# A change to a kernel

A Trainium2 kernel in raw Bass. Each change is traced through the code before it is run; then its result is given, and at the end why.

## The inputs

From the reference program:

~~~python
kernel_name = 'mk_decoder_preln_d1_seqx_r8_d09ab9'
~~~

The reference program's inputs, by name, type and shape:

~~~text
x: float32 [32, 64, 256]
ctx_512: float32 [32, 64, 64]
L0_attn_ln_q_g: float32 [256]
L0_attn_ln_q_b: float32 [256]
L0_attn_Wq: float32 [256, 256]
L0_attn_bq: float32 [256]
L0_attn_ln_kv_g: float32 [256]
L0_attn_ln_kv_b: float32 [256]
L0_attn_Wkv: float32 [256, 512]
L0_attn_bkv: float32 [512]
L0_attn_ln_h_g: float32 [16]
L0_attn_ln_h_b: float32 [16]
L0_attn_Wo: float32 [256, 256]
L0_attn_bo: float32 [256]
L0_xattn_Wq: float32 [2048, 256]
L0_xattn_w_kc_q: float32 [16, 128, 192]
L0_xattn_w_kc_kv: float32 [16, 128, 64]
L0_xattn_W_qr: float32 [16, 192, 64]
L0_xattn_W_kr: float32 [16, 64, 64]
L0_xattn_Wo: float32 [256, 2048]
L0_ffn_Wr: float32 [256, 8]
L0_ffn_Wg: float32 [8, 256, 256]
L0_ffn_Wu: float32 [8, 256, 256]
L0_ffn_Wd: float32 [8, 256, 256]
~~~

## The kernel

This version passes the check below. Parts that the changes do not touch are left out, as marked.

~~~python
from contextlib import ExitStack
import numpy as np
import concourse.bass as bass
from concourse import mybir
F32 = mybir.dt.float32
F32R = mybir.dt.float32r
I32 = mybir.dt.int32
ALU = mybir.AluOpType
ACT = mybir.ActivationFunctionType
AX = mybir.AxisListType.X
EPS = 1e-5
B, S, D = 32, 64, 256
P = 128
NT = B * S // P
KD = D // P
H, HD = 16, 16
NP = H // 2
VW = 2 * HD + 2
XH, XK, XC, XQ = 16, 128, 64, 192
HQ = XQ // 2
E, F = 8, 256
KF = F // P
def constants():
# ... lines 24 to 46 left out
    sel = np.zeros((P, 4, P))
# ... lines 48 to 53 left out
    c["before"] = np.tile((i[None, :] < i[:, None]).astype(np.float64).reshape(1, -1), (P, 1))
    c["power"] = np.tile(np.array([[-0.5, -0.5, 0.5, 0.5] + [-0.5] * 32]), (P, 1))
    return {k: np.ascontiguousarray(v, dtype=np.float32) for k, v in c.items()}
class Waits:
    def __init__(self, engine):
        self.engine, self.passed = engine, {}
    def wait_ge(self, sem, n):
        if n > self.passed.get(sem.name, 0):
            self.engine.wait_ge(sem, n)
            self.passed[sem.name] = n
class Space:
    def __init__(self, nc, start):
        self.nc, self.at = nc, start
    def __call__(self, name, shape, dt=F32):
        t = self.nc.alloc_sbuf_tensor_at(name, shape, dt, offset=self.at)
        self.at += (4 * int(np.prod(shape[1:])) + 31) // 32 * 32
        assert self.at <= 229300, (name, self.at)
# ... lines 71 to 96 left out
def decoder(nc, a, const_dram, const_at, out):
    with ExitStack() as ctx:
        ctx.enter_context(nc.allow_non_contiguous_dma(reason="small parameter vectors"))
        sem = lambda name: ctx.enter_context(nc.semaphore(name))
        bank = [ctx.enter_context(nc.psum_tensor(f"bank{i}", [P, 512], F32)) for i in range(8)]
        keep = Space(nc, 16512)
        x = keep("x", [P, NT * D])
        cst = keep("cst", [P, const_at["_"]])
        C = lambda name: cst[:, const_at[name][0]:const_at[name][1]]
        sel = keep("sel", [16, 4, P], F32R)
        stat = keep("stat", [P, 4, 6])
        mv = keep("mv", [P, 4, 2])
        rstd = keep("rstd", [P, 4])
        small = keep("small", [P, 4])
        top = keep("top", [P, 4])
# ... lines 112 to 117 stand in the diff
        ihl = keep("ihl", [P, 16], F32R)
        invT = keep("invT", [16, P], F32R)
        ssb = [keep(f"ssb{i}", [P, 512]) for i in range(2)]
        ex = [keep(f"ex{i}", [P, 512]) for i in range(2)]
        xhat = keep("xhat", [P, 4, D])
        xth = keep("xth", [P, KD, 512], F32R)
        xtl = keep("xtl", [P, KD, 512], F32R)
        ident = C("ident")
        s1 = Space(nc, keep.at)
        yr = [Space(nc, s1.at)("yr0", [P, 2, 512])]
        w1 = s1("w1", [P, KD, 3 * D])
        w1h, w1l = s1("w1h", [P, KD, 3 * D], F32R), s1("w1l", [P, KD, 3 * D], F32R)
# ... lines 130 to 147 left out
        kept_at = s1.at
        wo1 = s1("wo1", [P, KD, D])
        borow = s1("borow", [P, D])
        qT = [s1(f"qT{i}", [P, 2, 256]) for i in range(2)]
        kbd = [s1(f"kbd{i}", [P, 2, 4, P]) for i in range(2)]
        vbd = [s1(f"vbd{i}", [P, 4, NP * VW]) for i in range(2)]
# ... lines 154 to 156 left out
        w2 = Space(nc, keep.at)
        wbh = w2("wbh", [P, KD, 2, XH * HQ], F32R)
        wbl = w2("wbl", [P, KD, 2, XH * HQ], F32R)
        assert w2.at <= kept_at
        wqk = w2("wqk", [P, 4, 2, 3, P])
        w2.at = max(w2.at, keep.at + 4 * 4 * E * KD * F)
# ... lines 163 to 180 left out
        rotated_at = a2.at
        m4 = [[a2(f"m{i}_{n}", [P, 512]) for n in range(4)] for i in range(2)]
        rope = [[a2(f"r{i}_{n}", [P, 512]) for n in range(2)] for i in range(6)]
        queries_at = a2.at
        qc = a2("qc", [P, NP, 512])
        rd = [a2(f"rd{i}", [P, 512]) for i in range(2)]
        s3 = Space(nc, keep.at)
        wgh, wgl = s3("wgh", [P, E, KD, F], F32R), s3("wgl", [P, E, KD, F], F32R)
        wuh, wul = s3("wuh", [P, E, KD, F], F32R), s3("wul", [P, E, KD, F], F32R)
        assert s3.at <= w2.at - 4 * NP * D
        s4 = Space(nc, w2.at)
# ... lines 192 to 197 left out
        assert s4.at <= third
# ... lines 199 to 202 left out
        s5 = Space(nc, max(s4.at, rotated_at))
        raw = [s5(f"raw{i}", [P, 3, KD, F]) for i in range(3)]
        assert s5.at <= queries_at
        wdh, wdl = s5("wdh", [P, E, KF, D], F32R), s5("wdl", [P, E, KF, D], F32R)
        d_cst, d_x0, d_x1, d_w1, d_ln = sem("d_cst"), sem("d_x0"), sem("d_x1"), sem("d_w1"), sem("d_ln")
        d_brow, d_hcol, d_wo1, d_stage = sem("d_brow"), sem("d_hcol"), sem("d_wo1"), sem("d_stage")
        d_ctx, d_wr, d_out = sem("d_ctx"), sem("d_wr"), sem("d_out")
        d_raw = [sem(f"d_raw{i}") for i in range(3)]
        s_phase = sem("phase")
        s_sel, s_zero, s_ones = sem("sel_made"), sem("vbd_zero"), sem("vbd_ones")
        s_bwide, s_w1, s_kcol, s_bias, s_crow, s_csplit = (
            sem("bwide_made"), sem("w1_split"), sem("kcol_made"), sem("bias_rows"), sem("crow_made"), sem("crow_split"))
        s_w1h, s_crh = sem("w1_high"), sem("crow_high")
        s_cvps, s_cvT, s_obps, s_borow = sem("value_bias_T"), sem("cvT_made"), sem("out_bias"), sem("borow_made")
        s_stat, s_mv, s_var, s_top, s_rstd, s_xhat = (
            sem("stat"), sem("mv"), sem("var"), sem("top"), sem("rstd"), sem("xhat"))
        s_xhatT, s_xth, s_xtl, s_hrow = sem("xhatT"), sem("xth"), sem("xtl"), sem("hrow")
        s_qk, s_qkb, s_p2, s_p3, s_p01, s_rotg, s_rotv = (
            sem("qk"), sem("qkb"), sem("p2"), sem("p3"), sem("p01"), sem("rot_g"), sem("rot_v"))
# ... lines 222 to 230 stand in the diff
            sem("keysT_ps"), sem("keysT"), sem("fold_ps"), sem("fold_high"), sem("fold_low"), sem("woT_ps"), sem("woT_a"), sem("woT_v"))
        c_wqk0, c_fps, c_fb = sem("wqk_zero"), sem("fold2_ps"), sem("fold2")
        c_kvc, c_kvt, c_kvr, c_kvbd, c_kvTp, c_kvT = (
            sem("kv_c"), sem("kvt"), sem("kvr"), sem("kvbd"), sem("kvbdT_ps"), sem("kvbdT"))
        c_stat, c_mv, c_var, c_rstd, c_xhat, c_xhatT, c_xth, c_xtl = (
            sem("c_stat"), sem("c_mv"), sem("c_var"), sem("c_rstd"), sem("c_xhat"), sem("c_xhatT"), sem("c_xth"), sem("c_xtl"))
        c_proj, c_rm, c_ropeG, c_ropeV, c_lat, c_qb = (
            sem("c_proj"), sem("c_rm"), sem("c_ropeG"), sem("c_ropeV"), sem("c_lat"), sem("c_qb"))
        c_S, c_ssb, c_ssbT, c_maxs, c_mh, c_ml, c_maxTT, c_maxT, c_shift, c_ex = (
            sem("c_S"), sem("c_ssb"), sem("c_ssbT"), sem("c_maxs"), sem("c_mhigh"), sem("c_mlow"), sem("c_maxTT"), sem("c_maxT"),
            sem("c_shift"), sem("c_ex"))
        c_sums, c_inv, c_ih, c_il, c_ctxv, c_invTT, c_invT, c_spread, c_rd, c_cn, c_co, c_xc = (
            sem("c_sums"), sem("c_inv"), sem("c_ihigh"), sem("c_ilow"), sem("c_ctxv"), sem("c_invTT"), sem("c_invT"),
            sem("c_spread"), sem("c_rd"), sem("c_norm"), sem("c_out"), sem("c_x"))
        e_hi, e_we, e_wd, e_wrh, e_wrl = sem("e_whigh"), sem("e_we"), sem("e_wd"), sem("e_wrh"), sem("e_wrl")
        e_log, e_emax, e_elog, e_exp, e_cmpa, e_cmpb, e_rank, e_top2, e_esum, e_ew = (
            sem("e_logits"), sem("e_emax"), sem("e_elog"), sem("e_exp"), sem("e_cmpa"), sem("e_cmpb"), sem("e_rank"),
            sem("e_top2"), sem("e_esum"), sem("e_ew"))
        e_proj, e_silu, e_gu, e_hh, e_hlG, e_hlV, e_down, e_acc = (
            sem("e_proj"), sem("e_silu"), sem("e_gu"), sem("e_hhigh"), sem("e_hlowG"), sem("e_hlowV"), sem("e_down"), sem("e_acc"))
        def mm(e, o, l, r, start, stop):
            return e.matmul(o, l, r, start=start, stop=stop, skip_group_check=True)
        def mm3(e, o, lh, ll, rh, rl, start, stop):
            mm(e, o, lh, rh, start, False)
            mm(e, o, lh, rl, False, False)
            return mm(e, o, ll, rh, False, stop)
        def transposes(e, pairs):
            for o, i in pairs:
                last = e.transpose(o, i, ident)
            return last
        tile = lambda t, n=1: x[:, t * D:(t + n) * D]
        x3 = x[:, :].rearrange("p (t d) -> p t d", d=D)
        half_cols = lambda c: slice(256 * (c % 2), 256 * (c % 2) + 256)
        cols = lambda c, t: slice(256 * (c % 2) + t * P, 256 * (c % 2) + (t + 1) * P)
        wide = lambda v: v[:, :].rearrange("p (h o) -> p h o", o=1).broadcast_to([P, 64, HD])
        qk_pair = qkb[:, :, :].rearrange("p t (h f two) -> p (t h) f two", f=8, two=2)
        qk_even, qk_odd = qk_pair[:, :, :, 0], qk_pair[:, :, :, 1]
        rot_c = C("rotc").rearrange("p (o f) -> p o f", o=1).broadcast_to([P, 64, 8])
        rot_s = C("rots").rearrange("p (o f) -> p o f", o=1).broadcast_to([P, 64, 8])
# ... lines 270 to 276 stand in the diff
        heads = lambda v: v.rearrange("p (n w) -> p n w", w=VW)
        wqk_rows = {(0, 0): [(0, 96)], (1, 0): [(96, 128)], (1, 1): [(0, 64)], (2, 1): [(64, 128)],
                    (2, 2): [(0, 32)], (3, 2): [(32, 64), (64, 128)]}
        ON_V = (1, 4, 7, 10, 11)
        def on_v(n):
            return sum(q <= n for q in ON_V)
        def wait_rope(w, blk, n):
            if n in ON_V:
                w.wait_ge(c_ropeV, 5 * blk + on_v(n))
            else:
                w.wait_ge(c_ropeG, 7 * blk + n + 1 - on_v(n))
        def wait_rope_free(w, blk, n):
            if n >= 0:
                wait_rope(w, blk, n)
            elif blk:
                wait_rope(w, blk - 1, n + 12)
# ... lines 293 to 345 stand in the diff
                    transposes(e, [(bank[0][:, k * 256 + t * P:k * 256 + (t + 1) * P], an[:, t, k * P:(k + 1) * P])
                                   for k in range(KD) for t in range(2)]).then_inc(s_anT, 1)
                elif s == 4:
                    w.wait_ge(s_aT, c + 1)
                    w.wait_ge(d_wo1, 16)
                    w.wait_ge(s_qkb, min(2 * c + 6, 16))
                    w.wait_ge(s_resid, c)
                    if c >= 6:
                        w.wait_ge(s_fold, 6 if c == 6 else 16)
                    for t in range(2):
                        for k in range(KD):
                            last = mm(e, bank[2][:, t * 256:(t + 1) * 256], aT[:, k, t * P:(t + 1) * P], wo1[:, k, :], k == 0, k == KD - 1)
                    last.then_inc(s_po, 1)
            def normed_T(c, s):
                if s == 1:
# ... lines 361 to 363 left out
                    w.wait_ge(s_keys, 2 * c - 2)
                    transposes(e, [(bank[0][:, k * 256 + t * P:k * 256 + (t + 1) * P], xhat[:, t, k * P:(k + 1) * P])
                                   for k in range(KD) for t in range(2)]).then_inc(s_xhatT, 1)
            def project_rotate(c, s):
                if s in (5, 7):
# ... lines 369 to 382 left out
                    mm(e, o[:, :], onesr[0:1, :], crh[0:1, :], False, False)
                    mm(e, o[:, :], onesr[0:1, :], crl[0:1, :], False, True).then_inc(s_qk, 1)
            def head_norm(c, s):
# ... lines 386 to 395 left out
                elif s in (6, 7):
# ... lines 397 to 401 left out
                    else:
                        w.wait_ge(s_keys, 2 * c + 1)
# ... lines 404 to 443 left out
            def outputs_T(g):
# ... lines 445 to 449 left out
                w.wait_ge(s_ex, 32)
# ... lines 451 to 517 left out
            def latents(blk, g, pair):
                n = 8 * blk + 2 * g + pair
                wait_rope(w, blk, 3 * g + pair + 1)
                wait_rope(w, blk, 3 * g + pair)
# ... lines 522 to 536 left out
            def cross_scores(blk, b):
# ... lines 538 to 542 left out
                mm(e, bank[2 + b % 2][:, :], kvbdT[:, b, :], qc[:, :, b * 64:(b + 1) * 64], True, True).then_inc(c_S, 1)
            def scores_T(blk, b):
# ... lines 545 to 547 left out
                transposes(e, [(bank[6][:, q * P:(q + 1) * P], ssb[b % 2][:, q * P:(q + 1) * P]) for q in range(4)]).then_inc(c_ssbT, 1)
# ... lines 549 to 555 left out
            def max_T(blk, b):
# ... lines 557 to 561 left out
                e.transpose(mrow_cross, mhl[:, :].bitcast(F32), ident).then_inc(c_maxTT, 1)
            def shift(blk, b):
# ... lines 564 to 567 left out
            def contexts(blk, b):
# ... lines 569 to 571 left out
                mm(e, bank[b % 2][:, :], kvbd[:, b, :], ex[b % 2][:, :], True, True).then_inc(c_ctxv, 1)
            def spread_a(blk, b):
                i = 8 * blk + b
                w.wait_ge(c_il, i + 1)
                e.transpose(bank[4][0:16, 0:P], ihl[:, :].bitcast(F32), ident).then_inc(c_invTT, 1)
# ... lines 577 to 606 left out
            def norm_T(blk, m):
                k, half = divmod(m, 2)
# ... lines 609 to 613 left out
                transposes(e, [(bank[7][:, 256 + t * P:256 + (t + 1) * P], xhat[:, 2 * half + t, k * P:(k + 1) * P]) for t in range(2)]).then_inc(c_xhatT, 1)
# ... lines 615 to 671 left out
            def down(blk, n):
                i = 8 * blk + n
                p2 = n % 2
# ... lines 675 to 677 left out
                for half in range(2):
                    w.wait_ge(e_acc, 2 * i - 1 + half)
                    for t in range(2):
                        for k in range(KF):
                            at = slice((2 * half + t) * P, (2 * half + t + 1) * P)
# ... lines 683 to 702 left out
        def vector(e):
# ... lines 704 to 733 left out
            def normed_T(c, s):
                if s == 1:
                    at = half_cols(c)
                    w.wait_ge(s_xth, c + 1)
                    w.wait_ge(s_proj, c - 1)
                    e.tensor_tensor(xtl[:, :, at], two_halves(bank[0]), xth[:, :, at].bitcast(F32), ALU.subtract).then_inc(s_xtl, 1)
# ... lines 740 to 742 left out
                    e.tensor_scalar(hrow[c % 2][:, 2:4], rstd[:, 2:4], 4.0, None, ALU.mult).then_inc(s_hrow, 1)
            def project_rotate(c, s):
                if s == 8:
                    w.wait_ge(s_qkb, 2 * c + 2)
                    w.wait_ge(s_rotg, c)
                    e.tensor_tensor(pv[3], qk_odd, rot_c, ALU.mult).then_inc(s_p3, 1)
                    e.tensor_tensor(pv[0], qk_even, rot_c, ALU.mult)
                elif s == 9:
                    e.tensor_tensor(pv[1], qk_odd, rot_s, ALU.mult).then_inc(s_p01, 1)
                    w.wait_ge(s_p01, c + 1)
                    w.wait_ge(s_ynT, 2 * c - 2)
                    e.tensor_tensor(yr_pair[c % 2][:, :, :, 0], pv[0], pv[1], ALU.subtract).then_inc(s_rotv, 1)
            def head_norm(c, s):
                y3 = yr_head[c % 2]
                if s == 0:
                    w.wait_ge(s_rotv, c + 1)
                    w.wait_ge(s_rotg, c + 1)
                    e.tensor_reduce(hsum[:, :], y3, AX, ALU.add).then_inc(s_hsum, 1)
                elif s == 1:
                    w.wait_ge(s_hsum, c + 1)
                    e.scalar_tensor_tensor(y3, wide(hsum), -1.0 / HD, y3, ALU.mult, ALU.add).then_inc(s_cent, 1)
                elif s == 3:
                    w.wait_ge(s_sq, c + 1)
                    e.tensor_reduce(hvar[:, :], sq[:, :, :].rearrange("p t (h d) -> p (t h) d", d=HD), AX, ALU.add).then_inc(s_hss, 1)
                    w.wait_ge(s_hss, c + 1)
                    w.wait_ge(s_hrow, c + 1)
                    for t in range(2):
                        last = e.tensor_scalar(hvar[:, 32 * t:32 * t + 32], hvar[:, 32 * t:32 * t + 32], hrow[c % 2][:, t:t + 1], EPS, ALU.mult, ALU.add)
                    last.then_inc(s_hvar, 1)
                elif s == 4:
                    w.wait_ge(s_hvar, c + 1)
                    e.tensor_scalar(newton[:, :].bitcast(I32), hvar[:, :].bitcast(I32), 1, None, ALU.logical_shift_right).then_inc(s_newt, 1)
                    e.tensor_scalar(half_v[:, :], hvar[:, :], -0.5, None, ALU.mult)
                    w.wait_ge(s_newt, 11 * c + 1)
                    e.tensor_scalar(hstd[:, :].bitcast(I32), newton[:, :].bitcast(I32), -1.0, float(0x5f3759df), ALU.mult, ALU.add).then_inc(s_newt, 1)
                if s in (4, 5):
                    for n in (0, 1) if s == 4 else (2,):
                        w.wait_ge(s_newt, 11 * c + 2 + 3 * n)
                        e.tensor_tensor(newton[:, :], hstd[:, :], hstd[:, :], ALU.mult).then_inc(s_newt, 1)
                        w.wait_ge(s_newt, 11 * c + 3 + 3 * n)
                        e.tensor_tensor(newton[:, :], newton[:, :], half_v[:, :], ALU.mult).then_inc(s_newt, 1)
                        w.wait_ge(s_newt, 11 * c + 4 + 3 * n)
                        e.scalar_tensor_tensor(hstd[:, :], newton[:, :], 1.5, hstd[:, :], ALU.add, ALU.mult).then_inc(s_newt, 1)
                if s == 5:
                    w.wait_ge(s_newt, 11 * c + 11)
                    for t in range(2):
                        last = e.tensor_scalar(hstd[:, 32 * t:32 * t + 32], hstd[:, 32 * t:32 * t + 32], hrow[c % 2][:, 2 + t:3 + t], None, ALU.mult)
                    last.then_inc(s_yn2, 1)
# ... lines 791 to 809 stand in the diff
                        o4 = heads(bank[6 + t][:, 0:NP * VW])
                        w.wait_ge(s_av, 4 * c + 4)
                        e.reciprocal(rden[:, t, :].rearrange("p (n w) -> p n w", w=2), o4[:, :, 2 * HD:VW]).then_inc(s_rden, 1)
                        w.wait_ge(s_rden, 2 * c + t + 1)
                        w.wait_ge(s_anT, c)
                        last = e.tensor_tensor(
                            an[:, t, :].rearrange("p (n h d) -> p n h d", n=NP, h=2), o4[:, :, 0:2 * HD].rearrange("p n (h d) -> p n h d", h=2),
                            rden[:, t, :].rearrange("p (n h o) -> p n h o", n=NP, o=1).broadcast_to([P, NP, 2, HD]), ALU.mult)
                    last.then_inc(s_an, 1)
                elif s == 5:
                    w.wait_ge(s_po, c + 1)
                    w.wait_ge(s_xb, c + 1)
                    e.tensor_tensor(tile(2 * c, 2), bank[2][:, :], tile(2 * c, 2), ALU.add).then_inc(s_resid, 1)
            def weights():
                w.wait_ge(d_cst, 16)
                w.wait_ge(d_ln, 64)
                for n in range(2):
                    for k in range(KD):
                        last = e.tensor_scalar(bwide[:, n, k, :], C("ones"), lncol[:, 2 * n + 1, k:k + 1], None, ALU.mult)
# ... lines 829 to 831 left out
                for k in range(KD):
                    for n, lo, hi in ((0, 0, D), (2, D, 3 * D)):
                        e.tensor_scalar(w1h[:, k, lo:hi], w1[:, k, lo:hi], lncol[:, n, k:k + 1], None, ALU.mult).then_inc(s_w1h, 1)
                        done += 1
                        w.wait_ge(s_w1h, done)
                        last = e.scalar_tensor_tensor(w1l[:, k, lo:hi], w1[:, k, lo:hi], lncol[:, n, k:k + 1], w1h[:, k, lo:hi].bitcast(F32),
                                                      ALU.mult, ALU.subtract)
                last.then_inc(s_w1, 1)
                w.wait_ge(d_hcol, 256)
                for n in range(2):
                    last = e.tensor_scalar(kcol[:, n, :], hcol[:, :], C("parity")[:, n:n + 1], None, ALU.mult)
# ... lines 843 to 850 left out
                e.tensor_tensor(crl[:, :], crow[:, 0:512], crh[:, :].bitcast(F32), ALU.subtract)
# ... lines 852 to 855 left out
            def queries_fold(hp):
                for k in range(KD):
                    src = bank[1 + k][:, 0:2 * XQ].rearrange("p (g t q) -> p g t q", g=2, t=2)
                    at = lambda v: v[:, k, :, 2 * hp * HQ:(2 * hp + 2) * HQ].rearrange("p t (g q) -> p g t q", g=2)
                    w.wait_ge(s_fh, 2 * hp + k + 1)
                    e.tensor_tensor(at(wbl), src, at(wbh).bitcast(F32), ALU.subtract).then_inc(s_fold, 1)
            def first_norm(s):
# ... lines 863 to 878 left out
                elif s in (7, 8):
# ... lines 880 to 882 left out
                    e.tensor_tensor(xtl[:, :, half_cols(c)], two_halves(bank[0]), xth[:, :, half_cols(c)].bitcast(F32), ALU.subtract).then_inc(s_xtl, 1)
# ... lines 884 to 950 left out
            def scores_T(blk, b):
                i = 8 * blk + b
                w.wait_ge(c_ssbT, i + 1)
                e.tensor_reduce(maxs[:, :], segments(bank[6]), AX, ALU.max).then_inc(c_maxs, 1)
                w.wait_ge(c_maxs, i + 1)
                w.wait_ge(c_maxTT, i)
                e.tensor_copy(mhl[:, 0:8], maxs[:, :]).then_inc(c_mh, 1)
                w.wait_ge(c_mh, i + 1)
                e.tensor_tensor(mhl[:, 8:16], maxs[:, :], mhl[:, 0:8].bitcast(F32), ALU.subtract).then_inc(c_ml, 1)
            def max_T(blk, b):
# ... lines 961 to 963 left out
                e.tensor_copy(maxT[:, :], mrow_cross).then_inc(c_maxT, 1)
# ... lines 965 to 968 left out
            def split_inverse(blk, b):
# ... lines 970 to 974 left out
                e.tensor_tensor(ihl[:, 8:16], inv[:, :], ihl[:, 0:8].bitcast(F32), ALU.subtract).then_inc(c_il, 1)
# ... lines 976 to 980 left out
            def normalise(blk, b):
# ... lines 982 to 984 left out
                e.tensor_tensor(qc[:, :, b * 64:(b + 1) * 64], bank[b % 2][:, :].rearrange("p (n s) -> p n s", s=S),
                                rd[b % 2][:, :].rearrange("p (n s) -> p n s", s=S), ALU.mult).then_inc(c_cn, 1)
# ... lines 987 to 1008 left out
            def norm_T(blk, m):
                k, half = divmod(m, 2)
                at = slice(256 * half, 256 * half + 256)
                w.wait_ge(c_xth, 4 * blk + m + 1)
                e.tensor_tensor(xtl[:, k, at], bank[7][:, 256:512], xth[:, k, at].bitcast(F32), ALU.subtract).then_inc(c_xtl, 1)
# ... lines 1014 to 1020 left out
            for blk in range(4):
# ... lines 1022 to 1025 left out
                for s in range(10):
# ... lines 1027 to 1031 left out
                    if blk == 3 and s == 8:
# ... lines 1033 to 1035 left out
                        e.tensor_tensor(wrl[:, :, :], wr[:, :, :], wrh[:, :, :].bitcast(F32), ALU.subtract).then_inc(e_wrl, 1)
# ... lines 1037 to 1040 left out
            def route(blk):
                l3 = bank[6][:, 0:4 * E].rearrange("p (t n) -> p t n", n=E)
                w.wait_ge(e_log, blk + 1)
                e.tensor_reduce(emax[:, :], l3, AX, ALU.max).then_inc(e_emax, 1)
                w.wait_ge(e_emax, blk + 1)
                e.tensor_tensor(ew[:, :, :], l3, per_tile(emax), ALU.subtract).then_inc(e_elog, 1)
            def route_top(blk):
# ... lines 1048 to 1054 left out
                e.tensor_tensor(cmpb[:, :, :, :], cmpb[:, :, :, :], before, ALU.mult).then_inc(e_cmpb, 1)
# ... lines 1056 to 1058 left out
                e.tensor_reduce(rank[:, :, :], cmpa[:, :, :, :], AX, ALU.add).then_inc(e_rank, 1)
                w.wait_ge(e_rank, blk + 1)
                e.scalar_tensor_tensor(ew[:, :, :], rank[:, :, :], 2.0, ew[:, :, :], ALU.is_lt, ALU.mult).then_inc(e_top2, 1)
                w.wait_ge(e_top2, blk + 1)
                e.tensor_reduce(esum[:, :], ew[:, :, :], AX, ALU.add).then_inc(e_esum, 1)
# ... lines 1064 to 1066 left out
                e.tensor_tensor(ew[:, :, :], ew[:, :, :], per_tile(esum), ALU.mult).then_inc(e_ew, 1)
            def gate_up(blk, n):
                i = 8 * blk + n
                p2 = n % 2
                for f in range(KF):
# ... lines 1072 to 1077 left out
                    e.tensor_tensor(gu[f][:, :], bank[2 + f][:, :], sg[f][:, :], ALU.mult).then_inc(e_gu, 1)
                    if f:
                        w.wait_ge(e_hh, 2 * i + 2)
                        e.tensor_tensor(hhl[p2][:, f, :], gu[f][:, :], hhh[p2][:, f, :].bitcast(F32), ALU.subtract).then_inc(e_hlV, 1)
            def down(blk, n):
                i = 8 * blk + n
                w.wait_ge(e_ew, blk + 1)
                for half in range(2):
                    w.wait_ge(e_down, 2 * i + half + 1)
                    w.wait_ge(e_acc, 2 * i - 1 + half)
                    for t in range(2):
                        tt = 2 * half + t
# ... lines 1090 to 1092 left out
            def down_weights(n):
                w.wait_ge(e_hi, 7 + n if n < 3 else 3 * n + 3)
                e.tensor_tensor(wdl[:, n, :, :], raw[n % 3][:, 2, :, :], wdh[:, n, :, :].bitcast(F32), ALU.subtract).then_inc(e_wd, 1)
# ... lines 1096 to 1116 left out
            for blk in range(4):
# ... lines 1118 to 1129 left out
                if blk < 3:
                    w.wait_ge(e_proj, 32 * (blk + 1))
                    for k in range(KD):
                        w.wait_ge(c_xth, 16 + 2 * blk + k + 1)
                        e.tensor_tensor(xtl[:, k, :], bank[6 + k][:, :], xth[:, k, :].bitcast(F32), ALU.subtract).then_inc(c_xtl, 1)
# ... lines 1135 to 1138 left out
        def scalar(e):
# ... lines 1140 to 1146 left out
            e.activation(sel[:, :, :], C("sel").rearrange("p (x c) -> p x c", x=4)[0:16], ACT.Copy).then_inc(s_sel, 1)
            e.activation(selp[:, :, :], C("sel").rearrange("p (x c) -> p x c", x=4)[0:16], ACT.Copy, scale=-1.0).then_inc(s_sel, 1)
            def normed_T(c, s):
                if s == 1:
                    w.wait_ge(s_xhatT, c + 1)
                    w.wait_ge(s_proj, c - 1)
                    e.activation(xth[:, :, half_cols(c)], two_halves(bank[0]), ACT.Copy).then_inc(s_xth, 1)
            def project_rotate(c, s):
                if s in (5, 7):
# ... lines 1156 to 1159 left out
                    e.activation(qkb[:, t, :], bank[1 + t][:, :], ACT.Copy).then_inc(s_qkb, 1)
            def head_norm(c, s):
                p2 = c % 2
                if s == 2:
                    w.wait_ge(s_cent, c + 1)
                    w.wait_ge(s_hss, c)
                    e.activation(sq[:, :, :], yr[p2][:, :, :], ACT.Square).then_inc(s_sq, 1)
                elif s == 3:
                    w.wait_ge(s_proj, c + 1)
                    w.wait_ge(s_av, 4 * c - 4)
                    w.wait_ge(s_ones, 2)
                    for b in range(4):
                        r, t = slice(64 * (b % 2), 64 * (b % 2) + 64), b // 2
                        for h2 in range(2):
                            last = e.activation(
                                heads(vbd[p2][64 * h2:64 * h2 + 64, b, :])[:, :, HD * h2:HD * h2 + HD],
                                bank[1][r, t * D:(t + 1) * D].rearrange("p (n h d) -> p n h d", n=NP, h=2)[:, :, h2, :], ACT.Copy)
                    last.then_inc(s_val, 1)
# ... lines 1178 to 1184 stand in the diff
                    w.wait_ge(s_kcol, 1)
                    for h2 in range(2):
                        last = e.activation(
# ... lines 1188 to 1209 stand in the diff
                    w.wait_ge(s_po, c)
                    e.activation(aT[:, :, :], two_halves(bank[0]), ACT.Copy).then_inc(s_aT, 1)
            def keys_T(n):
                w.wait_ge(s_kTp, n + 1)
                if n < 8:
                    e.activation(wqrT[:, n, :], bank[1][0:XC, 0:4 * HQ], ACT.Copy).then_inc(s_kT, 1)
                else:
                    e.activation(wkrT[:, 8 * (n - 8):8 * (n - 8) + 8, :], bank[1][0:XC, :].rearrange("p (h d) -> p h d", d=XC), ACT.Copy).then_inc(s_kT, 1)
            def queries_fold(hp):
                for k in range(KD):
                    src = bank[1 + k][:, 0:2 * XQ].rearrange("p (g t q) -> p g t q", g=2, t=2)
                    w.wait_ge(s_fps, 2 * hp + k + 1)
# ... lines 1222 to 1226 left out
                    e.activation(wbh[:, k, :, 2 * hp * HQ:(2 * hp + 2) * HQ].rearrange("p t (g q) -> p g t q", g=2), src, ACT.Copy).then_inc(s_fh, 1)
            def first_norm(s):
                if s in (7, 8):
# ... lines 1230 to 1232 left out
                    e.activation(xth[:, :, half_cols(c)], two_halves(bank[0]), ACT.Copy).then_inc(s_xth, 1)
            def outputs(g):
                if g % 2 == 0:
                    w.wait_ge(s_wops, g + 1)
                    w.wait_ge(s_fold, 16)
                    e.activation(woT[:, 2 * g:2 * g + 2, :], bank[1][:, :].rearrange("p (h n) -> p h n", h=2), ACT.Copy).then_inc(s_woA, 1)
            for part, c, s in self_schedule():
# ... lines 1240 to 1249 left out
                elif part == "out_bias":
                    w.wait_ge(s_cvps, 1)
                    e.activation(cvT[:, :, :], bank[6][:, 0:2 * P].rearrange("p (k c) -> p k c", k=KD), ACT.Copy).then_inc(s_cvT, 1)
# ... lines 1253 to 1263 left out
            for j in range(3):
                for two in range(2):
                    n = 2 * j + two
                    w.wait_ge(c_fps, n + 1)
                    for h in (j, j + 1):
                        src = bank[n][:, :].rearrange("p (g t x d) -> p g t x d", g=2, t=2, x=2)[:, :, :, h - j, :]
                        at = slice(64 * (h % 2), 64 * (h % 2) + 64)
# ... lines 1271 to 1275 left out
            for g in range(4):
                n = 6 + g
                w.wait_ge(c_fps, n + 1)
                e.activation(wop[:, 2 * g:2 * g + 2, :], bank[n % 8][:, :].rearrange("p (q n) -> p q n", q=2), ACT.Copy).then_inc(c_fb, 1)
            e.drain().then_inc(s_phase, 1)
            def latents(blk, g, pair):
# ... lines 1282 to 1284 left out
                e.activation(qc[:, 2 * g + pair, :], bank[4 + pair][:, :], ACT.Copy).then_inc(c_qb, 1)
            def context_diag_T(blk):
                w.wait_ge(c_kvTp, blk + 1)
                w.wait_ge(c_S, 8 * blk)
                for n in range(2):
                    e.activation(kvbdT[:, 4 * n:4 * n + 4, :], bank[6 + n][:, :].rearrange("p (b c) -> p b c", c=P), ACT.Copy).then_inc(c_kvT, 1)
            def copy_cross(blk, b):
# ... lines 1292 to 1294 left out
                e.activation(ssb[b % 2][:, :], bank[2 + b % 2][:, :], ACT.Copy).then_inc(c_ssb, 1)
            def spread_b(blk, b):
# ... lines 1297 to 1299 left out
                e.activation(rd[b % 2][:, :], bank[5][:, :], ACT.Copy).then_inc(c_rd, 1)
            def cross_attention(blk, s):
# ... lines 1302 to 1305 left out
                if s <= 7:
# ... lines 1307 to 1311 left out
                    e.activation(ex[s % 2][:, :], bank[2 + s % 2][:, :], ACT.Exp, scale=1.0).then_inc(c_ex, 1)
            def norm_T(blk, m):
                k, half = divmod(m, 2)
                w.wait_ge(c_xhatT, 4 * blk + m + 1)
                w.wait_ge(c_proj, 24 * (blk + 1))
                e.activation(xth[:, k, 256 * half:256 * half + 256], bank[7][:, 256:512], ACT.Copy).then_inc(c_xth, 1)
            def weights_high(n, m):
                hi = (wgh, wuh, wdh)[m]
                w.wait_ge(d_raw[n % 3], 48 * (n // 3 + 1))
                e.activation(hi[:, n, :, :], raw[n % 3][:, m, :, :], ACT.Copy).then_inc(e_hi, 1)
# ... lines 1322 to 1342 left out
            def gate_up(blk, n):
                i = 8 * blk + n
                for f in range(KF):
# ... lines 1346 to 1350 left out
                    e.activation(hhh[n % 2][:, f, :], gu[f][:, :], ACT.Copy).then_inc(e_hh, 1)
            w.wait_ge(s_phase, 15)
            w.wait_ge(e_elog, 1)
            e.activation(ew[:, :, :], ew[:, :, :], ACT.Exp).then_inc(e_exp, 1)
            for n in range(3):
                weights_high(n, 2)
            for blk in range(4):
# ... lines 1358 to 1362 left out
                if blk < 3:
                    w.wait_ge(e_proj, 32 * (blk + 1))
                    for k in range(KD):
                        w.wait_ge(c_xhatT, 16 + 2 * blk + k + 1)
                        e.activation(xth[:, k, :], bank[6 + k][:, :], ACT.Copy).then_inc(c_xth, 1)
                    w.wait_ge(e_elog, blk + 2)
                    e.activation(ew[:, :, :], ew[:, :, :], ACT.Exp).then_inc(e_exp, 1)
            e.drain().then_inc(s_phase, 1)
        def gpsimd(e):
# ... lines 1372 to 1376 left out
            for t in vbd:
                e.tensor_copy(t[:, :, :].rearrange("p b (n w) -> p (b n) w", w=VW)[:, :, 2 * HD:VW],
                              C("half").rearrange("p (o w) -> p o w", o=1).broadcast_to([P, 4 * NP, 2])).then_inc(s_ones, 1)
# ... lines 1380 to 1385 left out
            def project_rotate(c, s):
                if s == 8:
                    w.wait_ge(s_qkb, 2 * c + 2)
                    e.tensor_tensor(pv[2], qk_even, rot_s, ALU.mult).then_inc(s_p2, 1)
# ... lines 1390 to 1419 left out
            def context(blk):
# ... lines 1421 to 1423 left out
                e.tensor_tensor(kvr[:, :, :], ctxs[:, :, :], spread_over("kvc", 0, XC), ALU.mult).then_inc(c_kvc, 1)
                w.wait_ge(c_kvr, blk)
                e.tensor_tensor(kvt[:, :, 0:hc], ctxs[:, :, hc:XC], spread_over("kvs", 0, hc), ALU.mult)
                e.tensor_tensor(kvt[:, :, hc:XC], ctxs[:, :, 0:hc], spread_over("kvs", hc, XC), ALU.mult).then_inc(c_kvt, 1)
# ... lines 1428 to 1447 left out
            def weights_low(n, m):
                hi, lo = ((wgh, wgl), (wuh, wul))[m]
                w.wait_ge(e_hi, 2 * n + m + 1 if n < 3 else 3 * n + m + 1)
                e.tensor_tensor(lo[:, n, :, :], raw[n % 3][:, m, :, :], hi[:, n, :, :].bitcast(F32), ALU.subtract).then_inc(e_we, 1)
# ... lines 1452 to 1469 left out
            for blk in range(4):
                for n in range(E):
# ... lines 1472 to 1474 left out
                    e.tensor_tensor(hhl[n % 2][:, 0, :], gu[0][:, :], hhh[n % 2][:, 0, :].bitcast(F32), ALU.subtract).then_inc(e_hlG, 1)
# ... lines 1476 to 1546 left out
def kernel(**inputs):
# ... lines 1548 to 1556 left out
    parts, at, n = [], {}, 0
    for name, c in constants().items():
        at[name] = (n, n + c.shape[1])
# ... lines 1560 to 1566 left out
~~~

## The check

Each version is built for the chip and then run in the instruction-level simulator with its race detector on. The run must end, and the outputs must be finite and agree with the reference within bounds. A version can fail by a data race, a semaphore race, a deadlock, NaN or inf, wrong values, a read of memory that it has not written, or a refusal by the build. The simulator fills memory that was never written with NaN and refuses most reads of bytes that still belong to an earlier tile.

## Change 1, to the kernel above

~~~diff
--- before.py
+++ after.py
@@ -112,6 +112,8 @@
         hrow = [keep(f"hrow{i}", [P, 4]) for i in range(2)]
         maxT = keep("maxT", [16, P], F32R)
         maxs = keep("maxs", [P, 8])
+        qmax = [keep(f"qmax{i}", [P, 8]) for i in range(2)]
+        nmax = [keep(f"nmax{i}", [P, 8]) for i in range(2)]
         mhl = keep("mhl", [P, 16], F32R)
         selp = keep("selp", [16, 4, P], F32R)
         inv = keep("inv", [P, 8])
@@ -222,9 +224,8 @@
         s_hsum, s_cent, s_sq, s_proj, s_val, s_hss, s_hvar = (
             sem("hsum"), sem("centred"), sem("sq"), sem("proj"), sem("values"), sem("hss"), sem("hvar"))
         s_newt, s_yn2, s_yn, s_ynT, s_keys = sem("newton"), sem("hscale"), sem("yn"), sem("ynT"), sem("keys")
-        s_S, s_ssb, s_ssbT, s_maxs, s_mh, s_ml, s_maxTT, s_maxT, s_shift, s_ex, s_av = (
-            sem("S"), sem("ssb"), sem("ssbT"), sem("maxs"), sem("mhigh"), sem("mlow"), sem("maxTT"), sem("maxT"),
-            sem("shift"), sem("ex"), sem("av"))
+        s_S, s_maxs, s_nmax, s_ex, s_exT, s_exs, s_av = (
+            sem("S"), sem("maxs"), sem("nmax"), sem("ex"), sem("exT"), sem("exs"), sem("av"))
         s_rden, s_an, s_xb, s_anT, s_aT, s_po, s_resid = (
             sem("rden"), sem("an"), sem("xb"), sem("anT"), sem("aT"), sem("attn_out"), sem("resid"))
         s_kTp, s_kT, s_fps, s_fh, s_fold, s_wops, s_woA, s_woV = (
@@ -270,7 +271,6 @@
         pv = [q[:, :].rearrange("p (h f) -> p h f", f=8) for q in prod]
         yr_pair = [y[:, :, :].rearrange("p t (h f two) -> p (t h) f two", f=8, two=2) for y in yr]
         yr_head = [y[:, :, :].rearrange("p t (h d) -> p (t h) d", d=HD) for y in yr]
-        mrow_self = bank[6][0:16, NP * VW:NP * VW + P]
         mrow_cross = bank[7][0:16, 0:P]
         segments = lambda b: b[:, :].rearrange("p (n l) -> p n l", l=64)
         two_halves = lambda b: b[:, :].rearrange("p (k n) -> p k n", k=KD)
@@ -293,53 +293,43 @@
         X_ADDS = {(0, 0): 1, (0, 1): 2, (1, 0): 3, (1, 1): 4, (2, 1): 5, (3, 1): 6}
         def tensor(e):
             w = Waits(e)
-            def scores(c, j):
-                n, r, p2 = 4 * c + j, slice(32 * j, 32 * j + 32), c % 2
+            def scores(c, pair):
+                p2 = c % 2
                 w.wait_ge(s_keys, 2 * c + 2)
-                w.wait_ge(s_ex, n - 1)
-                for tt in range(2):
-                    for b in range(4):
-                        last = mm(e, bank[3 + j % 2][:, (tt * 4 + b) * 64:(tt * 4 + b + 1) * 64], kbd[p2][r, tt, b, :],
-                                  qT[p2][r, tt, b * 64:(b + 1) * 64], tt == 0 and b == 0, tt == 1 and b == 3)
+                w.wait_ge(s_ex, 4 * c + 2 * pair)
+                for q in range(4):
+                    tt, half = divmod(q, 2)
+                    for b in range(2 * half, 2 * half + 2):
+                        for j in (2 * pair, 2 * pair + 1):
+                            r, at = slice(32 * j, 32 * j + 32), 64 * (b % 2)
+                            last = mm(e, bank[3 + j % 2][at:at + 64, q * P:(q + 1) * P], qT[p2][r, tt, b * 64:(b + 1) * 64], kbd[p2][r, tt, b, :], True, True)
                 last.then_inc(s_S, 1)
-            def values(c, j):
-                w.wait_ge(s_ex, 4 * c + j + 1)
+            def weights_T(c, u):
+                n = 4 * c + u
+                w.wait_ge(s_ex, n + 1)
+                w.wait_ge(s_exs, n)
+                transposes(e, [(bank[5][:, q * P:(q + 1) * P], ex[u % 2][:, q * P:(q + 1) * P]) for q in range(4)]).then_inc(s_exT, 1)
+            def values(c, u):
+                n = 4 * c + u
+                w.wait_ge(s_exs, n + 1)
                 w.wait_ge(s_val, c + 1)
                 w.wait_ge(s_an, c)
-                for tt in range(2):
-                    for b in range(4):
-                        n = tt * 4 + j
-                        last = mm(e, bank[6 + b // 2][64 * (b % 2):64 * (b % 2) + 64, n * VW:(n + 1) * VW],
-                                  ex[j % 2][:, (tt * 4 + b) * 64:(tt * 4 + b + 1) * 64], vbd[c % 2][:, b, n * VW:(n + 1) * VW], True, True)
+                for q in range(4):
+                    tt, half = divmod(q, 2)
+                    for b in range(2 * half, 2 * half + 2):
+                        at, h = 64 * (b % 2), tt * 4 + u
+                        last = mm(e, bank[6 + half][at:at + 64, h * VW:(h + 1) * VW], ssb[u % 2][:, q * P + at:q * P + at + 64],
+                                  vbd[c % 2][:, b, h * VW:(h + 1) * VW], True, True)
                 last.then_inc(s_av, 1)
             def attention(c, s):
-                if s == 1:
-                    scores(c, 0)
-                elif s and s % 2 == 0:
-                    j = s // 2 - 1
-                    n = 4 * c + j
-                    w.wait_ge(s_ssb, n + 1)
-                    w.wait_ge(s_maxs, n)
-                    transposes(e, [(bank[5][:, q * P:(q + 1) * P], ssb[j % 2][:, q * P:(q + 1) * P]) for q in range(4)]).then_inc(s_ssbT, 1)
-                    if j:
-                        values(c, j - 1)
-                    if j < 3:
-                        scores(c, j + 1)
-                    w.wait_ge(s_ml, n + 1)
-                    w.wait_ge(s_maxT, n)
-                    e.transpose(mrow_self, mhl[:, :].bitcast(F32), ident).then_inc(s_maxTT, 1)
-                elif s >= 3:
-                    j = (s - 3) // 2
-                    n = 4 * c + j
-                    w.wait_ge(s_maxT, n + 1)
-                    w.wait_ge(s_sel, 2)
-                    for q in range(4):
-                        last = mm(e, bank[3 + j % 2][:, q * P:(q + 1) * P], sel[:, q, :], maxT[:, :], False, q == 3)
-                    last.then_inc(s_shift, 1)
+                if s in (0, 4):
+                    scores(c, s // 4)
+                if s in (3, 4, 7, 8):
+                    values(c, (3, 4, 7, 8).index(s))
+                if s in (2, 3, 6, 7):
+                    weights_T(c, (2, 3, 6, 7).index(s))
             def attention_out(c, s):
-                if s == 1:
-                    values(c, 3)
-                elif s == 3:
+                if s == 3:
                     w.wait_ge(s_an, c + 1)
                     w.wait_ge(s_keys, min(2 * c + 4, 16))
                     w.wait_ge(s_xtl, 10 if c == 7 else min(c + 4, 8))
@@ -791,19 +781,14 @@
                     w.wait_ge(s_yn2, c + 1)
                     e.tensor_tensor(y3, y3, wide(hstd), ALU.mult).then_inc(s_yn, 1)
             def attention(c, s):
-                if s and s % 2 == 0:
-                    j = s // 2 - 1
-                    n = 4 * c + j
-                    w.wait_ge(s_ssbT, n + 1)
-                    e.tensor_reduce(maxs[:, :], segments(bank[5]), AX, ALU.max).then_inc(s_maxs, 1)
+                for u in {0: (0, 1), 4: (2, 3)}.get(s, ()):
+                    n = 4 * c + u
+                    w.wait_ge(s_S, 2 * c + u // 2 + 1)
+                    w.wait_ge(s_nmax, n - 1)
+                    e.tensor_reduce(qmax[u % 2][:, :], segments(bank[3 + u % 2]), AX, ALU.max).then_inc(s_maxs, 1)
                     w.wait_ge(s_maxs, n + 1)
-                    w.wait_ge(s_maxTT, n)
-                    e.tensor_copy(mhl[:, 0:8], maxs[:, :]).then_inc(s_mh, 1)
-                    w.wait_ge(s_mh, n + 1)
-                    e.tensor_tensor(mhl[:, 8:16], maxs[:, :], mhl[:, 0:8].bitcast(F32), ALU.subtract).then_inc(s_ml, 1)
-                    w.wait_ge(s_maxTT, n + 1)
-                    w.wait_ge(s_shift, n)
-                    e.tensor_copy(maxT[:, :], mrow_self).then_inc(s_maxT, 1)
+                    w.wait_ge(s_ex, n - 1)
+                    e.tensor_scalar(nmax[u % 2][:, :], qmax[u % 2][:, :], -0.25, None, ALU.mult).then_inc(s_nmax, 1)
             def attention_out(c, s):
                 if s == 2:
                     for t in range(2):
@@ -1178,7 +1163,7 @@
                 elif s in (6, 7):
                     t = s - 6
                     w.wait_ge(s_ynT, 2 * c + t + 1)
-                    w.wait_ge(s_S, 4 * c - 4)
+                    w.wait_ge(s_S, 2 * c - 2)
                     w.wait_ge(d_hcol, 256)
                     e.activation(qT[p2][:, :, t * P:(t + 1) * P], bank[0][:, 0:256].rearrange("p (t n) -> p t n", t=2), ACT.Identity,
                                  bias=hcol[:, 1:2], scale=hcol[:, 0:1])
@@ -1188,22 +1173,22 @@
                             kbd[p2][:, :, 2 * t:2 * t + 2, 64 * h2:64 * h2 + 64], bank[0][:, 256:512].rearrange("p (t b l) -> p t b l", t=2, b=2),
                             ACT.Identity, bias=kcol[:, h2, 1:2], scale=kcol[:, h2, 0:1])
                     last.then_inc(s_keys, 1)
-            def copy_scores(c, j):
-                n = 4 * c + j
-                w.wait_ge(s_S, n + 1)
-                w.wait_ge(s_ssbT, n - 1)
-                e.activation(ssb[j % 2][:, :], bank[3 + j % 2][:, :], ACT.Copy).then_inc(s_ssb, 1)
             def attention(c, s):
-                if s == 1:
-                    copy_scores(c, 0)
-                elif s and s % 2 == 0 and s < 8:
-                    copy_scores(c, s // 2)
-                elif s >= 3 and s % 2:
-                    j = (s - 3) // 2
-                    n = 4 * c + j
-                    w.wait_ge(s_shift, n + 1)
+                if s in (1, 2, 5, 6):
+                    u = (1, 2, 5, 6).index(s)
+                    n = 4 * c + u
+                    w.wait_ge(s_nmax, n + 1)
+                    w.wait_ge(s_exT, n - 1)
+                    for h in range(8):
+                        last = e.activation(ex[u % 2][:, h * 64:(h + 1) * 64], bank[3 + u % 2][:, h * 64:(h + 1) * 64], ACT.Exp,
+                                            bias=nmax[u % 2][:, h:h + 1], scale=0.25)
+                    last.then_inc(s_ex, 1)
+                if s in (2, 3, 6, 7):
+                    u = (2, 3, 6, 7).index(s)
+                    n = 4 * c + u
+                    w.wait_ge(s_exT, n + 1)
                     w.wait_ge(s_av, n - 1)
-                    e.activation(ex[j % 2][:, :], bank[3 + j % 2][:, :], ACT.Exp, scale=0.25).then_inc(s_ex, 1)
+                    e.activation(ssb[u % 2][:, :], bank[5][:, :], ACT.Copy).then_inc(s_exs, 1)
             def attention_out(c, s):
                 if s == 3:
                     w.wait_ge(s_anT, c + 1)
~~~

### Trace

1. The hunks, in order.
- Hunk 1: adds `qmax`, `nmax`, two [128, 8] fp32 tiles each, 128 bytes per partition in `keep`.
- Hunk 2: drops `s_ssb`, `s_ssbT`, `s_mh`, `s_ml`, `s_maxTT`, `s_maxT`, `s_shift`; adds `s_nmax`, `s_exT`, `s_exs`.
- Hunk 3: removes `mrow_self` (bank 6).
- Hunk 4, TensorE: `scores` swaps operands and writes banks 3 and 4 per pair; `weights_T` transposes `ex` into bank 5; `values` reads `ssb`, writes banks 6, 7; `values(c, 3)` moves to s = 8.
- Hunk 5, VectorE: max of banks 3, 4 into `qmax`, times -0.25 into `nmax`.
- Hunk 6, ScalarE: the `s_S` wait before `qT`/`kbd` becomes `2 * c - 2`.
- Hunk 7, ScalarE: eight Exp per unit into `ex`, then a copy of bank 5 into `ssb`.

2. Counts per chunk c, with n = 4c + u. `s_S` rises 2; `s_maxs`, `s_nmax`, `s_ex`, `s_exT`, `s_exs`, `s_av` rise 4. Totals after c = 7: `s_S` 16, the others 32. The unchanged waits `s_av >= 4c + 4`, `s_av >= 4c - 4` and `s_ex >= 32` still match. Each semaphore has one incrementing engine. `s_S >= 2c - 2` means both pairs of chunk c-2, the last readers of `qT[p2]` and `kbd[p2]`: for c = 2 it needs 2, for c = 7 it needs 12, reached after chunk 5. The parity matches.

3. Can two row tiles hit one bank in `scores`? Operands sit at partitions 32j..32j+32. Pair 0 sends j = 0 to bank 3 and j = 1 to bank 4; pair 1 sends j = 2 to bank 3, j = 3 to bank 4. Inside a pair each row tile owns its bank. The Trainium skill, "PSUM — Partial Sum Buffer", warns that different row tiles must not write one bank at once. Between pairs, `w.wait_ge(s_ex, 4 * c + 2 * pair)` needs Exp of units 0 and 1, which follow `s_nmax`, which follows `s_S` of pair 0, so pair 0 has completed. For pair 0 of c = 3 it needs 12, all Exp of chunk 2.

4. Shapes and flags. `qT[r, tt, b*64:...]` is [32, 64], `kbd[r, tt, b, :]` is [32, 128], the output is 64 partitions at 0 or 64 by 128 columns. q = 0: b = 0, 1, columns 0..127; q = 3: tt = 1, b = 2, 3, columns 384..511. Both partition halves of all four column blocks are written, so the whole bank is filled. Each matmul is `True, True`; a start clears bits only, not data, and nothing accumulates afterwards.

5. Do VectorE and ScalarE meet in one bank? The reduce on bank 3 (u = 0) precedes `s_maxs`, then `s_nmax >= n + 1` gates the Exp on bank 3. VectorE meanwhile reads bank 4 for u = 1, a different bank. The reduce for u = 2 waits `s_S >= 2c + 2`, which follows Exp of u = 0, 1 by step 3. TensorE's overwrite follows the reduces through the same chain.

6. `qmax`, `nmax`. Writer before first read: the reduce writes `qmax[u % 2]` whole, and `s_maxs >= n + 1` guards the same-engine read. Rewrite of `qmax`: `s_nmax >= n - 1` covers unit n-2, the last reader of that parity; n = 6 needs 5, posted by unit 4. Rewrite of `nmax`: `s_ex >= n - 1` covers Exp of unit n-2. For n = 0, 1 the waits are at most 0 and `Waits` skips them. `nmax[:, h:h + 1]` is a [128, 1] fp32 SBUF bias, the same form as `hcol[:, 1:2]`, and a legal per-partition operand.

7. `ex`, bank 5, `ssb`. Exp n rewrites `ex[u % 2]` after `s_exT >= n - 1`, the transpose of unit n-2. `weights_T` waits `s_ex >= n + 1` for its input and `s_exs >= n` for the copy of unit n-1 out of bank 5. The copy waits `s_exT >= n + 1` and `s_av >= n - 1`, the `values` of unit n-2 that read that `ssb`. `values` waits `s_exs >= n + 1`. At n = 31: 32, 31; 32, 30; 32, all reachable. One increment on the last Exp covers eight writes on ScalarE's strict FIFO queue; matmuls complete in program order as the Trainium skill, "TensorE: Matmul & The Clock Gate", states.

8. Values. Bank rows are 64(b % 2) + query, columns q·128 + 64·h2 + key. `segments` gives segment 2q + h2, the same h that Exp slices. Exp computes exp(0.25·s − 0.25·max), at most 1. After the transpose, bank 5 rows are (h2, key) and column q·128 + 64(b % 2) + query. `values` reads `q * P + at` with b = 2·half + b % 2, `h = tt * 4 + u` and `bank[6 + half]`, equal to the old `n = tt * 4 + j` and `6 + b // 2`. Example: q = 3, b = 3, u = 1 reads columns 448..511, h = 5, writes bank 7 partitions 64..127, columns 170..203. Other partition rows of `kbd` are scaled by `kcol` parity as before. The softmax is the same function.

9. Can the new order deadlock? Within attention, TensorE issues S0, T0, V0, T1, S1, V1, T2, V2, T3, V3. ScalarE issues E0, E1, C0, C1, E2, E3, C2, C3. T0 needs E0; C0 needs T0; V0 and T1 need C0; S1 needs E1; C1 needs T1; E2 needs `nmax` 2, which needs S1 and E0; C2 needs T2 and V0; C3 needs T3 and V1. No cycle. VectorE waits at s = 0 and 4 on a TensorE step of the same s.

10. Waits now met earlier. `scores` waits `s_keys >= 2c + 2` at s = 0 instead of 1; ScalarE posts it at head_norm s = 6, 7, an earlier round if the old s = 1 was to work. `values(c, 0)` at s = 3 waits `s_an >= c`, posted by VectorE at attention_out(c-1) s = 2, which needs `s_av >= 4c`, now posted at s = 8 of attention(c-1). The old `values(c, 3)` in attention_out s = 1 shows attention_out(c) trails attention(c). VectorE's s = 2 step precedes its s = 4 wait on S1. `self_schedule` is left out, so whether it calls attention with s = 0 and the order of parts within a step are not visible; the old guards `s and s % 2 == 0` show s = 0 is passed.

11. Removed waits. `s_sel >= 2` went with the shift matmuls. The cross `shift` body is left out; both `sel` activations open ScalarE's queue, and TensorE's waits on `s_keys` and `s_ex` come from later ScalarE instructions, which finish after them. `maxs`, `mhl`, `maxT` lose their self-attention users, which removes accesses only. Bank 6 is also used by `out_bias`, and the waits of `out_bias` and `outputs_T` are mostly left out; the printed `s_ex >= 32` no longer implies transposes into bank 5 are done for other engines, but TensorE's own writes stay in program order, and ScalarE drains before `s_phase`. A TensorE write to bank 5 in `outputs_T` against copy C3 is not shown in the printed lines. A leftover use of a deleted semaphore name appears nowhere in the printed code.

12. Space grows 128 bytes; all later regions shift from `keep.at` together, and the total cannot be formed.

13. No printed line yields a fault. The riskiest new access is pair 1 of `scores` writing bank 3 from a different row tile while VectorE and ScalarE read it, closed by `w.wait_ge(s_ex, 4 * c + 2 * pair)`. Remaining doubt lies in the omitted schedule and the later reuse of bank 5. The version is expected to pass.

Verdict before the run: it passes the check (chance of passing: 72 in 100).

### Result

The version passed the check. It also gave the right result on a Trainium2 chip.

## Why change 1 passed

A near version failed with a data race:

~~~text
PsumBankConflict: PSUM bank conflict (core 0): PE WRITE(bank3) and the earlier PE WRITE(bank3) both use PSUM bank 3, partitions 0-31, and nothing orders them: the earlier instruction is PE instruction #69 and engine PE is only synchronized with PE instructions through #56. PSUM collision: two Tensor Engine matmuls from different row tiles (stationary operands at SBUF partitions 0 and 32, tiling mode 32x64) write the same PSUM bank quadrant (partitions 0-63 and 0-63) without ordering. The PE array runs different row tiles of one tiling mode concurrently; on trn2 this is NRT error 1004 (PSUM_COLLISION) at 4 or more fp32 columns per matmul and silently wrong sums at 1-2 columns.
[cut]
~~~

From that version to this one (the hunks that bear on the fault; 6 others are left out):

~~~diff
--- before.py
+++ after.py
@@ -293,13 +294,14 @@
         def tensor(e):
             w = Waits(e)
-            def scores(c, u):
-                n, p2, (tt, pair) = 4 * c + u, c % 2, divmod(u, 2)
-                w.wait_ge(s_keys, 2 * c + pair + 1)
-                w.wait_ge(s_ex, n - 1)
-                for j in range(4):
-                    r = slice(32 * j, 32 * j + 32)
-                    for b in range(2 * pair, 2 * pair + 2):
-                        at = 64 * (b % 2)
-                        last = mm(e, bank[3 + u % 2][at:at + 64, j * P:(j + 1) * P], qT[p2][r, tt, b * 64:(b + 1) * 64], kbd[p2][r, tt, b, :], True, True)
+            def scores(c, pair):
+                p2 = c % 2
+                w.wait_ge(s_keys, 2 * c + 2)
+                w.wait_ge(s_ex, 4 * c + 2 * pair)
+                for q in range(4):
+                    tt, half = divmod(q, 2)
+                    for b in range(2 * half, 2 * half + 2):
+                        for j in (2 * pair, 2 * pair + 1):
+                            r, at = slice(32 * j, 32 * j + 32), 64 * (b % 2)
+                            last = mm(e, bank[3 + j % 2][at:at + 64, q * P:(q + 1) * P], qT[p2][r, tt, b * 64:(b + 1) * 64], kbd[p2][r, tt, b, :], True, True)
                 last.then_inc(s_S, 1)
             def weights_T(c, u):
~~~

The weak spot is `scores`, whose matmuls contract over 32 partitions, `slice(32 * j, 32 * j + 32)`, so each j is its own row tile. The rule comes from the Trainium skill, "PSUM — Partial Sum Buffer": different row tiles must not write one bank at the same time, and software has to order them. The message agrees with that page.

The passing line picks the bank from the row tile: `bank[3 + j % 2]` with `j in (2 * pair, 2 * pair + 1)`. In one call bank 3 gets only j = 0 or j = 2, and bank 4 only j = 1 or j = 3. Between calls, `w.wait_ge(s_ex, 4 * c + 2 * pair)` needs the Exp steps that follow the earlier call's `s_S`, so its matmuls are complete. Dropping that wait is not run.

The near version ran `for j in range(4)` into one `bank[3 + u % 2]` with no wait inside the loop. The message names stationary operands at partitions 0 and 32, both writing partitions 0-63 of bank 3. That is likely j = 0 and j = 1 with `at` = 0. Their columns `j * P` differ, which does not help: the conflict goes by bank and quadrant.

The trace in hindsight. Step 3 decided it: it mapped each j to its bank, cited the row-tile rule, and closed the gap between pairs with the `s_ex` wait. That mapping is what the near version lacked; step 13 named pair 1's write to bank 3, closed by that wait, as the riskiest new access.

Steps 10, 11 and 12 rested on left-out lines: the schedule passing s = 0, the `sel` activations said to "open ScalarE's queue", later use of banks 5 and 6, and the space total. Step 7 took ScalarE completion order from queue order. The pass settles the schedule, space and bank-reuse doubts for the simulator; the chip run separately gave the right result.

To carry over. When a change reorders matmuls that contract over 32-partition slices, list for each PSUM bank which start partitions of the stationary operand write it between two waits. More than one row tile of one tiling mode per bank and quadrant without a completion wait or an explicit drain between them is a collision, even at disjoint columns.
